# A change to a kernel

A Trainium2 kernel in raw Bass. Each change is traced through the code before it is run; then its result is given, and at the end why.

## The inputs

From the reference program:

~~~python
kernel_name = 'mk_perceiver_d1_seqx_r2_ca53b5'
~~~

The reference program's inputs, by name, type and shape:

~~~text
x: float32 [8, 64, 512]
ctx_1024: float32 [8, 1601, 512]
mask_BxS2_ik0: int32 [8, 1601]
L0_xattn_q_w: float32 [512, 512]
L0_xattn_q_b: float32 [512]
L0_xattn_k_w: float32 [512, 512]
L0_xattn_k_b: float32 [512]
L0_xattn_v_w: float32 [512, 512]
L0_xattn_v_b: float32 [512]
L0_attn_W_q: float32 [512, 512]
L0_ffn_gate_w: float32 [512, 8]
L0_ffn_gate_b: float32 [8]
L0_ffn_w1: float32 [8, 512, 2048]
L0_ffn_b1: float32 [8, 2048]
L0_ffn_w2: float32 [8, 2048, 512]
L0_ffn_b2: float32 [8, 512]
~~~

## The kernel

This version passes the check below. Parts that the changes do not touch are left out, as marked.

~~~python
from contextlib import ExitStack
import concourse.bass as bass
from concourse import mybir
ALU = mybir.AluOpType
ACT = mybir.ActivationFunctionType
AX = mybir.AxisListType
F32 = mybir.dt.float32
F32R = mybir.dt.float32r
BF16 = mybir.dt.bfloat16
I32 = mybir.dt.int32
U32 = mybir.dt.uint32
P = 128
BANK = 512
B, S, D = 8, 64, 512
LASTB = B - 1
T = B * S
TT = T // P
C = D // P
# ... lines 19 to 27 left out
E, F = 8, 2048
LASTE = E - 1
NP = F // 512
FC = 4
SLOTS = 192
ST = 2
TAIL = SLOTS - P
BLOCKS = -(-T // SLOTS)
CAP = BLOCKS * SLOTS
HI, LO_TAIL, LO_MAIN = slice(0, SLOTS), slice(SLOTS, SLOTS + TAIL), slice(SLOTS + TAIL, 2 * SLOTS)
SCALE = float(HD) ** -0.5
EPS = 1e-5
LOWEST = -3.0e38
def steps_of(last):
    steps = []
    for h in range(2):
        v = [("v", h, j) for j in range((KT + 1) // 2)]
        k = [] if h and last else [("k", 1 - h, j) for j in range(2 * NKC)]
        s = [[("s", 4 * h + 2 * i + rt, j) for j in (2 * u, 2 * u + 1) for rt in range(2)]
             for i in range(2) for u in range(2)]
        e = [("e", 4 * h + r, 0) for r in range(4)]
        t, w = [("t", 2 * h, 0)], [("w", 2 * h, 0), ("w", 2 * h + 1, 0)]
# ... lines 50 to 56 stand in the diff
            a = [("a", 0, j) for j in range(EARLY)]
            steps += k[:1] + a[:1] + k[1:2] + a[1:2] + k[2:3] + a[2:] + k[3:4] + [("l", 0, 0)] + k[4:5]
        else:
            steps += k[:5]
        steps += t + k[5:6] + w[:1] + k[6:] + w[1:]
    return steps
EARLY = TT - 1
EARLY_Q = 1
EARLY_B = 2 * EARLY
MINE = slice(0, EARLY * P)
STEPS = [steps_of(False), steps_of(True)]
ITEMS = [[s for s in steps if s[0] in "vskanq"] for steps in STEPS]
KV = [[s for s in items if s[0] in "kv"] for items in ITEMS]
NW = len(ITEMS[0])
NKV = len(KV[0])
FIRST_K = 2 * NKC
FIRST_C, REST_C = slice(0, C // 2), slice(C // 2, C)
# ... lines 74 to 81 stand in the diff
    return FILLED.index(name) + 1
def copied(name):
    return COPIED.index(name) + 1
def turns(step):
    if step[0] not in "tw":
# ... lines 87 to 113 left out
    last = j - PTD if j >= PTD else max(m for m in range(NPT) if m % PTD == j) - NPT
    return last + 1 + PTD
def layer(nc, x, ctxT, mask, qwT, kwT, vwT, wqT, bias3, v_b, gate_w, gate_b, w1, b1, w2, b2, out):
    with ExitStack() as top:
        def sem(name):
            return top.enter_context(nc.semaphore(name))
        def sb(stack, name, shape, dt):
            return stack.enter_context(nc.sbuf_tensor(name, shape, dt))
        x_rows = nc.dram_tensor("x_rows", (E * CAP, D), F32).ap()
        y_rows = nc.dram_tensor("y_rows", (LASTE * SLOTS, D), F32).ap()
        x_by_expert = x_rows.rearrange("(e s) d -> e s d", e=E)
        y_by_expert = y_rows.rearrange("(e s) d -> e s d", e=LASTE)
        work = [top.enter_context(nc.psum_tensor(f"work{i}", [P, BANK], F32)) for i in range(4)]
# ... lines 127 to 130 left out
        qT = sb(top, "qT", [P, C, T], F32)
# ... lines 132 to 135 left out
        xs = sb(top, "xs", [P, TT, D], F32)
        hn = sb(top, "hn", [P, TT, D], F32)
        with ExitStack() as m:
# ... lines 139 to 147 left out
            summed = sb(m, "summed", [P, 2 * P], F32)
# ... lines 149 to 154 left out
            xnT = sb(m, "xnT", [P, C, T], F32)
# ... lines 156 to 158 left out
        with ExitStack() as m:
            hT = sb(m, "hT", [P, C, T], F32)
            gT = sb(m, "gT", [P, C, T], F32)
# ... lines 162 to 175 left out
            idxf = sb(m, "idxf", [P, TT, 8], F32)
            iota_e = sb(m, "iota_e", [P, TT, E], F32)
            iota_s = sb(m, "iota_s", [P, SLOTS], F32)
            slot_id = sb(m, "slot_id", [P, BLOCKS, ST], F32)
            ones16 = sb(m, "ones16", [P, P], BF16)
            before = sb(m, "before", [P, P], BF16)
            wts = sb(m, "wts", [P, 4, TT], F32)
# ... lines 183 to 185 left out
            row_f = sb(m, "row_f", [P, 2, TT], F32)
            row_i = sb(m, "row_i", [P, 2, TT], U32)
            y_f = sb(m, "y_f", [P, 2, TT], F32)
            y_i = sb(m, "y_i", [P, 2, TT], U32)
            slot_f = sb(m, "slot_f", [P, 2, TT], F32)
            ours = sb(m, "ours", [P, 2, TT], F32)
            wk = sb(m, "wk", [P, 2, TT], F32)
# ... lines 193 to 195 left out
            total = sb(m, "total", [P, 4], F32)
# ... lines 197 to 199 left out
            cwT = sb(m, "cwT", [E, T], F32)
            placeT = sb(m, "placeT", [E, T], F32)
            place_e = sb(m, "place_e", [E, T], F32R)
# ... lines 203 to 205 left out
            xn = [sb(m, f"xn_{n}", [P, TT, D], F32R) for n in ("hi", "lo")]
            w1s = [sb(m, f"w1_{n}", [P, 2, C, 512], F32R) for n in ("hi", "lo")]
            hf = sb(m, "hf", [P, FC, SLOTS], F32)
# ... lines 209 to 211 left out
            hs = sb(m, "h", [P, 2, FC, 2 * SLOTS], F32R)
            xg = sb(m, "xg", [P, C, 2, SLOTS], F32R)
            pick = sb(m, "pick", [P, TT, SLOTS], F32R)
            put = sb(m, "put", [P, ST, T], F32R)
        wq2 = raw[:].rearrange("p a c n -> p (a c n)")[:, 0:C * D].rearrange("p (c n) -> p c n", c=C)
        vb = hn[:, TT - 1]
# ... lines 218 to 242 left out
        folded_done, att_rows = sem("low_rows_moved"), sem("attention_rows_ready")
        pt_full, pt_hi, pt_lo = sem("probabilities_transposed"), sem("probabilities_hi"), sem("probabilities_lo")
        pt_used = sem("probabilities_used")
        pv_free = sem("weighted_values_drained")
        mask_done = sem("mask_ready")
        att_over = sem("attention_over")
# ... lines 249 to 251 left out
        m_full, m_out = sem("mid_psum_full"), sem("mid_psum_copied")
        x_add, ln2 = sem("residual_added"), sem("residual_normalised")
        pre_done = sem("self_scores_ready")
        gate_diff, gate_exp = sem("gate_difference"), sem("gate_exponential")
        x_hi, x_lo = sem("moe_input_hi"), sem("moe_input_lo")
# ... lines 257 to 261 left out
        cw_done, cwT_done = sem("expert_weights_ready"), sem("expert_weights_transposed")
# ... lines 263 to 268 left out
        x_init, x_sent, ld_xr = sem("token_rows_initialised"), sem("token_rows_sent"), sem("expert_rows_loaded")
        base_done, rows_done, wk_done = sem("row_bases_ready"), sem("row_numbers_ready"), sem("row_weights_ready")
        y_main, y_low, y_sum = sem("output_rows_copied"), sem("output_low_lane_copied"), sem("output_tail_summed")
        y_stored, got = sem("output_rows_stored"), sem("output_rows_fetched")
# ... lines 273 to 279 stand in the diff
            return 0 if ph == 0 else 1 + E * (ph - 1) + e
        last_banks = [yb[2], yb[3], work[0], work[1]]
        block = top.enter_context(nc.Block())
        def own(eng, sem, value):
# ... lines 284 to 293 left out
        def _(sp):
# ... lines 295 to 323 left out
            sp.dma_start(xs[:], x.rearrange("(t p) d -> p t d", p=P)).then_inc(ld2[0], 16)
            sp.dma_start(vb, v_b.broadcast_to([P, D])).then_inc(ld2[0], 16)
            def first_rows(e):
                sp.dma_start(x_by_expert[e, 0:T], x).then_inc(x_init, 16)
                sp.dma_start(x_by_expert[e, T:CAP], x[0:CAP - T]).then_inc(x_init, 16)
# ... lines 329 to 334 left out
            first_rows(LASTE)
            sp.wait_ge(c_lo, NKC * B)
            sp.dma_start(wq2, wqT.rearrange("(c p) n -> p c n", p=P)).then_inc(ld2[1], 16)
            sp.wait_ge(w_free, count(LASTB, 1, ("v", 1, TPH - 1)))
            sp.dma_start(b1r[:], b1.rearrange("e (k j) -> (e k) j", j=P)).then_inc(ld2[4], 16)
# ... lines 340 to 356 left out
            def load_x(ph, e):
# ... lines 358 to 360 left out
                low, mid, high = ph * SLOTS, ph * SLOTS + P, (ph + 1) * SLOTS
                sp.dma_start(xrow[:, 0], src[:, low:mid, :].rearrange("o p d -> p (o d)")).then_inc(ld_xr, 16)
                sp.dma_start(xrow[0:TAIL, 1], src[:, mid:high, :].rearrange("o p d -> p (o d)")).then_inc(ld_xr, 16)
            def expert(ph, e, fresh=False, last=False):
                for p in range(NP):
                    if p < NP - 1:
                        load_w1(ph, e, p + 1, fresh and p == 0)
                    elif not last:
                        load_w1(ph, e + 1, 0)
                    load_w2(ph, e, p, fresh and p < 2)
                    if p == 1 and not last:
                        if fresh:
                            sp.wait_ge(x_sent, 16 * 2 * TT)
                        load_x(ph, e + 1)
            def experts(ph):
# ... lines 376 to 379 left out
                with nc.Fori(1, LASTE, engines=(mybir.EngineType.SP,), hint_back_edge=True) as e:
                    expert(ph, e)
                expert(ph, LASTE, last=True)
            experts(0)
            def crowded_experts(ph):
                experts(ph)
                if ph == BLOCKS - 1:
                    sp.wait_ge(y_out, TT * (scattered(ph, LASTE) + 2))
            overflow(sp, crowded_experts)
            for t in range(TT):
                sp.wait_ge(y_out, TT + t + 1)
                sp.dma_start(out[t * P:(t + 1) * P, :], xs[:, t]).then_inc(stored, 16)
            sp.wait_ge(stored, 16 * TT)
        @block.gpsimd
        def _(pool):
# ... lines 395 to 412 left out
            for t in range(TT):
                pool.tensor_tensor(xs[:, t], xs[:, t], vb, ALU.add).then_inc(vb_done, 1)
# ... lines 415 to 418 left out
            pool.sem_inc(att_over, 1)
            pool.wait_ge(att_over, 4)
# ... lines 421 to 425 left out
            pool.iota(slot_id[:], pattern=[[SLOTS, BLOCKS], [P, ST]], base=1, channel_multiplier=1,
                      allow_small_or_imprecise_dtypes=True).then_inc(zeroed, 1)
            pool.wait_ge(zeroed, 4)
            pool.tensor_scalar(slot_id[TAIL:P, :, 1], slot_id[TAIL:P, :, 1], -float(TAIL), None,
                               ALU.add).then_inc(zeroed, 1)
# ... lines 431 to 435 left out
            pool.iota(row_base[:], pattern=[[0, TT], [CAP, E]], base=-1, channel_multiplier=0,
                      allow_small_or_imprecise_dtypes=True).then_inc(base_done, 1)
            for t in range(TT):
                pool.wait_ge(x_hi, t + 1)
                pool.tensor_tensor(xn[1][:, t], hn[:, t], xn[0][:, t].bitcast(F32), ALU.subtract).then_inc(x_lo, 1)
            pool.wait_ge(rows_done, 1)
            pool.wait_ge(x_init, 16 * 2 * E)
            for k in range(2):
                for t in range(TT):
                    pool.indirect_dma_start(x_rows, bass.IndirectOffsetOnAxis(ap=row_i[:, k, t:t + 1], axis=0),
                                            hn[:, t], None).then_inc(x_sent, 16)
            for e in range(LASTE):
# ... lines 448 to 450 left out
                pool.dma_start(y_by_expert[e, P:SLOTS], y_out_rows[0:TAIL, 1]).then_inc(y_stored, 16)
            pool.wait_ge(wk_done, 1)
            pool.wait_ge(xg_full, 2)
            pool.wait_ge(y_stored, 32 * LASTE)
            for k in range(2):
                for t in range(TT):
                    pool.indirect_dma_start(got_rows[:, k, t], None, y_rows,
                                            bass.IndirectOffsetOnAxis(ap=y_i[:, k, t:t + 1], axis=0)).then_inc(got, 16)
        @block.scalar
        def _(act):
            def copy(dst, src, signal):
                act.activation(dst, src, ACT.Copy).then_inc(signal, 1)
            def ctx_hi(b, k):
                act.wait_ge(ld_raw[k % 2], 16 * (2 * b + k // 2 + 1))
                copy(cx[0][:, :, k * CC:(k + 1) * CC], raw[:, k % 2], c_hi)
            def root(o, ts):
                act.wait_ge(var_done, o)
                act.activation(stat[:, 44 + ts[0]:45 + ts[-1]], stat[:, 40 + ts[0]:41 + ts[-1]],
                               ACT.Sqrt).then_inc(root_done, 1)
            def key_hi(h, j, bank):
                k, m = j // 2, j % 2
                act.activation(kk[0][:, m, keys(k)], wide(work[bank], k), ACT.Identity,
                               bias=biasT[:, C + 2 * h + m:C + 2 * h + m + 1]).then_inc(kv_hi, 1)
            def kv_item(b, last, step):
                kind, h, j = step
                bank = bank_of(last, step)
                act.wait_ge(w_full, count(b, last, step))
                if kind == "k":
                    key_hi(h, j, bank)
                else:
                    n = min(2, KT - 2 * j)
                    src = by_pair((ptp if spare(step) else work)[bank], n)
                    dst = value_parts(vv, j, n)[0]
                    act.activation(dst[0], src[0], ACT.Copy)
                    copy(dst[1], src[1], kv_hi)
# ... lines 486 to 492 left out
            copy(biasT[:], pv[:, 0:3 * C], t_out)
            first = slice(0, D // 2)
            act.wait_ge(ld_kw0, 16)
            copy(kw[0][:, FIRST_C, first], kwraw[:, FIRST_C, first], kw0_hi)
            act.wait_ge(ld_c0, 16)
            copy(cx[0][:, FIRST_C, 0:CC], raw[:, 0, FIRST_C], c0_hi)
            act.wait_ge(ld_kw[0], 16)
            copy(kw[0][:, REST_C, first], kwraw[:, REST_C, first], w_hi)
            act.wait_ge(ld_raw[0], 16)
            copy(cx[0][:, REST_C, 0:CC], raw[:, 0, REST_C], c_hi)
# ... lines 503 to 505 left out
            root(1, range(TT))
            ctx_hi(0, 2)
            first_keys(range(2, 4))
            for c in range(C):
                act.wait_ge(t_full, c + 2)
                copy(xnT[:, c], yb[c][:], t_out)
# ... lines 512 to 515 left out
            copy(vw[0][:].rearrange("p (a b) n -> p a b n", a=2), vwraw, w_hi)
            for c in range(C):
                act.wait_ge(t_full, C + 2 + c)
                act.activation(qT[:, c], yb[c][:], ACT.Identity, bias=biasT[:, c:c + 1]).then_inc(q_done, 1)
                if c == 1:
                    act.wait_ge(ld_kw[1], 16)
                    copy(kw[0][:, :, D // 2:D], kwraw[:, :, D // 2:D], w_hi)
            first_keys(range(6, FIRST_K))
            def exponentials(b, r):
                act.wait_ge(nmx_done, 8 * b + r + 1)
                row = pr[:, r % 4, 0:LKP]
                total = rsum[:, b, r:r + 1] if isinstance(b, int) else rsum[:, bass.ds(b, 1), r]
                act.activation(row, row, ACT.Exp, bias=nmx[:, r:r + 1], accum_out=total).then_inc(exp_done, 1)
            def pt_item(b, j):
                act.wait_ge(pt_full, NPT * b + j + 1)
                act.wait_ge(pt_used, NPT * b + pt_before(j))
                n = min(2, KT - 2 * (j % TPH))
                copy(pt[:, j % PTD, 0:n, :, 0, :],
# ... lines 534 to 539 stand in the diff
            LAST_READ = {(CC * (k + 1) - 1) // (2 * P): k for k in range(NKC)}
            def body(b, last=False):
                for step in STEPS[last]:
                    kind, a, j = step
                    if kind in "kv":
                        kv_item(b, last, step)
                    if kind == "v" and a == 1 and j in LAST_READ and not last:
                        ctx_hi(b + 1, LAST_READ[j])
                    if kind == "e":
# ... lines 549 to 551 left out
                    if kind == "w":
                        fold(b, last, a)
                    if kind == "l":
                        root(2, range(EARLY))
# ... lines 556 to 559 left out
            act.sem_inc(att_over, 1)
            act.activation(stat[:, 60:61], ones[:, 0:1], ACT.Sqrt)
            def w1_part(ph, e, p, fresh=False):
                s, n = p % 2, e + E * ph
                act.wait_ge(ld_w1[s], 16 * (2 * n + p // 2 + 1))
                if not fresh:
                    act.wait_ge(h_full, FC * (NP * n + p - 1))
                copy(w1s[0][:, s], w1raw[:, s], w1_hi)
            def w2_part(ph, e, p, fresh=False):
                s, n = p % 2, e + E * ph
                act.wait_ge(ld_w2[s], 16 * (2 * n + p // 2 + 1))
# ... lines 571 to 604 stand in the diff
                    copy(xg[:, 2 * i:2 * i + 2, 0], yb[2 + i][:, 0:2 * SLOTS].rearrange("p (c n) -> p c n", c=2), xg_hi)
            def outputs(ph, e):
                act.wait_ge(p2_used, NP * (e + E * ph + 1))
                o = scattered(ph, e)
                if not (isinstance(o, int) and o == 0):
                    act.wait_ge(y_put, TT * o)
                else:
                    act.wait_ge(y_stored, 32 * LASTE)
                for i in range(ST):
                    copy(ys[0][:, i], yb[i][:], y_hi)
            def output_rows(e):
# ... lines 616 to 618 left out
                copy(y_low_rows[0:TAIL], yb[1][TAIL:P, :], y_low)
                copy(y_out_rows[:, 0], yb[0][:], y_main)
            def expert(ph, e, fresh=False, first=False, last=False):
                n = e + E * ph
                def low_part(p, f):
                    c = FC * (NP * n + p) + f
                    act.wait_ge(h_full, c + 1)
                    if not (fresh and p == 0):
# ... lines 627 to 629 left out
                    act.activation(hf[:, f], work[f][:, SLOTS:2 * SLOTS], ACT.Identity, bias=bias).then_inc(h_part, 1)
                def hidden_hi(p, f):
                    act.wait_ge(h_sum, FC * (NP * n + p) + f + 1)
                    if f == 0 and not (fresh and p < 2):
                        act.wait_ge(p2_used, NP * n + p - 1)
                    act.activation(hs[:, p % 2, f, HI], hf[:, f], ACT.Relu).then_inc(h_hi, 1)
                for p in range(NP):
                    if p == NP - 1 and not last:
                        w1_part(ph, e + 1, 0)
                    if p < NP - 1 and not (fresh and p == 0):
                        w1_part(ph, e, p + 1)
                    if not (fresh and p < 2):
                        w2_part(ph, e, p)
# ... lines 643 to 654 left out
            def experts(ph):
                if ph:
                    w1_part(ph, 0, 0)
                gathered(E * ph)
                expert(ph, 0, ph == 0, first=True)
                with nc.Fori(1, LASTE, engines=(mybir.EngineType.Activation,), hint_back_edge=True) as e:
                    expert(ph, e)
                expert(ph, LASTE, last=True)
                outputs(ph, LASTE)
            act.wait_ge(gate_diff, 1)
            act.activation(wts[:, 1], wts[:, 0], ACT.Exp).then_inc(gate_exp, 1)
# ... lines 666 to 668 left out
        def _(pe):
# ... lines 670 to 676 left out
            def plain(dst, lhs, rhs, n=C):
                for c in range(n):
                    last = pe.matmul(dst, lhs(c), rhs(c), start=(c == 0), stop=(c == n - 1))
                return last
# ... lines 681 to 696 left out
            def score_pair(b, last, a, k):
# ... lines 698 to 701 left out
                for i, j in PASSES:
                    for rt in range(2):
                        rows = slice(2 * HD * rt, 2 * HD * (rt + 1))
                        ins = pe.matmul(wide(work[bank_of(last, both[rt])], k), qbd[i][rows, cc, :],
# ... lines 706 to 712 left out
            def turn_tile(t, bank):
                for c in range(C):
                    last = pe.transpose(bank[:, c * P:(c + 1) * P], hn[:, t, c * P:(c + 1) * P], ident[:])
                return last
            def early_query(m_, bank):
                return plain(bank[:, MINE], lambda c: wq2[:, c, m_ * P:(m_ + 1) * P], lambda c: hT[:, c, MINE])
            def item(b, last, step):
                kind, a, k = step
# ... lines 721 to 731 left out
                elif kind == "v":
                    value_item(a, k, bank)
                elif kind == "a":
                    pe.wait_ge(att_rows, 4 * EARLY_B)
                    turn_rows_of(k, bank).then_inc(w_full, 1)
                elif kind == "n":
                    pe.wait_ge(ln2, k + 1)
                    turn_tile(k, bank).then_inc(w_full, 1)
                elif kind == "q":
                    if k == 0:
                        pe.wait_ge(ld2[1], 16)
                        pe.wait_ge(w_free, count(b, last, ("n", 0, EARLY - 1)))
                    early_query(k, bank).then_inc(w_full, 1)
            READY = {(0, 0): ((kw0_hi, w_hi), (c0_hi, c_hi)), (0, 1): ((c0_lo, c_lo),), (1, 0): ((kw0_lo, w_lo),)}
            for m in range(2):
                for i, j in PASSES:
                    for c in range(C):
# ... lines 749 to 751 left out
                        last = pe.matmul(work[m][:, 0:KC], kw[i][:, c, m * P:(m + 1) * P], cx[j][:, c, 0:KC],
                                         start=(c == 0 and (i, j) == PASSES[0]), stop=(c == C - 1 and (i, j) == PASSES[-1]))
                last.then_inc(w_full, 1)
            for j in range(2, 4):
                key_item(0, 0, j, work[j])
# ... lines 757 to 762 left out
            for j in range(4, 6):
                pe.wait_ge(w_free, j - 3)
                key_item(0, 0, j, work[j % 4])
            pe.wait_ge(t_out, C + 1)
            pe.wait_ge(ld_qw, 16)
            for m_ in range(C):
                plain(yb[m_][:], lambda c: qwraw[:, c, m_ * P:(m_ + 1) * P],
                      lambda c: xnT[:, c]).then_inc(t_full, 1)
            for j in range(6, FIRST_K):
                pe.wait_ge(w_free, j - 3)
                key_item(0, 0, j, work[j % 4])
# ... lines 774 to 787 left out
            def weigh(b, last, j):
# ... lines 789 to 791 left out
                if first == 0 and sums is pv:
                    pe.wait_ge(pv_free, 4 * b + g + 1)
# ... lines 794 to 821 left out
            pe.sem_inc(att_over, 1)
            def self_scores(t, bank):
                plain(bank[:, 0:P], lambda c: hT[:, c, t * P:(t + 1) * P],
                      lambda c: gT[:, c, t * P:(t + 1) * P]).then_inc(m_full, 1)
            def self_values(t, bank):
                pe.wait_ge(pre_done, 2 * (t + 1))
                pe.matmul(bank[:], pre[:, t], hn[:, t], start=True, stop=True).then_inc(m_full, 1)
            def logits(t):
                pe.wait_ge(m_out, copied(f"turn1_{t}"))
                return plain(work[0][:, t * E:(t + 1) * E], lambda c: hT[:, c, t * P:(t + 1) * P], lambda c: gw[:, c])
            pe.wait_ge(w_free, count(LASTB, 1, ITEMS[1][-1]))
            early_query(1, work[0]).then_inc(m_full, 1)
            pe.wait_ge(pt_lo, NPT * B + PTD)
            pe.wait_ge(att_rows, 4 * B)
            turn_rows_of(EARLY, yb[0]).then_inc(m_full, 1)
            pe.wait_ge(ld2[4], 16)
            pe.wait_ge(pv_free, 4 * B)
# ... lines 839 to 868 stand in the diff
                for u in range(t + 1):
                    last = pe.matmul(work[1][:, t * E:(t + 1) * E], (before if u == t else ones16)[:], chosen[:, u],
                                     start=(u == 0), stop=(u == t))
            last.then_inc(m_full, 1)
# ... lines 873 to 875 left out
            last.then_inc(m_full, 1)
            def gather(n):
                pe.wait_ge(pick_done, TT * (n + 1))
                for c in range(C):
                    dst = yb[2 + c // 2][:, (c % 2) * SLOTS:(c % 2 + 1) * SLOTS]
                    for t in range(TT):
                        for i in range(2):
                            last = pe.matmul(dst, xn[i][:, t, c * P:(c + 1) * P], pick[:, t],
# ... lines 884 to 886 left out
            def turn_tokens(n):
                pe.wait_ge(ld_xr, 32 * n)
                for st, rows in ((0, P), (1, TAIL)):
                    for c in range(C):
                        dst = yb[2 + c // 2][:, (c % 2) * SLOTS + st * P:(c % 2) * SLOTS + st * P + rows]
# ... lines 892 to 894 left out
            def places(o):
# ... lines 896 to 921 left out
            def hidden(n, p, fresh=False):
# ... lines 923 to 926 left out
                for f in range(FC):
                    if not fresh:
                        pe.wait_ge(h_sum, FC * (NP * n + p) + f - 3)
                    for c in range(C):
                        pe.matmul(work[f][:, 0:2 * SLOTS], w1s[0][:, s, c, f * P:(f + 1) * P],
                                  xg[:, c].rearrange("p i n -> p (i n)"), start=c == 0, stop=False)
                        last = pe.matmul(work[f][:, 0:SLOTS], w1s[1][:, s, c, f * P:(f + 1) * P], xg[:, c, 0],
# ... lines 934 to 956 left out
            def biases():
                pe.wait_ge(cwT_done, 1)
                pe.wait_ge(ld2[5], 16)
                for t in range(TT):
                    pe.matmul(yb[t][:], cwT[:, t * P:(t + 1) * P], b2s[:], start=True, stop=True).then_inc(m_full, 1)
            def turn_rows():
                for t in range(TT):
                    last = pe.transpose(yb[2][0:E, t * P:(t + 1) * P], place[:, t, 0:E], ident[:])
                last.then_inc(m_full, 1)
# ... lines 966 to 968 left out
                last.then_inc(m_full, 1)
# ... lines 970 to 1009 left out
        def _(dve):
            steps = [0]
            def step(ins):
                ins.then_inc(chain, 1)
                steps[0] += 1
            def join():
                dve.wait_ge(chain, steps[0])
# ... lines 1017 to 1022 left out
            def layer_norm(src, dst, signal, o, ts=range(TT)):
                for t in ts:
                    step(dve.bn_aggr(mv[:, t], st[:, t]))
                join()
                v, root, y, z = (stat[:, c + ts[0]:c + 1 + ts[-1]] for c in (40, 44, 32, 48))
                dve.tensor_scalar(v, mv[:, ts[0]:ts[-1] + 1, 1], EPS, None, ALU.add).then_inc(var_done, 1)
                dve.wait_ge(root_done, o)
                for ins in (lambda: dve.reciprocal(y, root),
                            lambda: dve.tensor_tensor(z, y, y, ALU.mult),
                            lambda: dve.tensor_tensor(z, z, v, ALU.mult),
                            lambda: dve.tensor_scalar(z, z, -0.5, 1.5, ALU.mult, ALU.add),
                            lambda: dve.tensor_tensor(y, y, z, ALU.mult)):
                    step(ins())
                    join()
                for t in ts:
                    dve.tensor_scalar(dst[:, t], src[:, t], mv[:, t, 0:1], stat[:, 32 + t:33 + t],
                                      ALU.subtract, ALU.mult).then_inc(signal, 1)
            def convert_mask(b):
                dve.wait_ge(ld_mask, 16 * (b + 1))
                dve.tensor_scalar(negmask[:, 0:LK], pr[:, 0, 0:LK].bitcast(I32), 0.0, LOWEST,
                                  ALU.is_gt, ALU.mult).then_inc(mask_done, 1)
# ... lines 1044 to 1061 left out
            layer_norm(xin, xin, ln1, 1)
            def key_lo(h, j, bank):
# ... lines 1064 to 1066 left out
                dve.scalar_tensor_tensor(out=kk[1][:, m, sl], in0=wide(work[bank], k),
                                         scalar=biasT[:, col:col + 1], in1=kk[0][:, m, sl].bitcast(F32),
                                         op0=ALU.add, op1=ALU.subtract).then_inc(w_free, 1)
# ... lines 1070 to 1082 left out
            def row_weights(ts):
                bs = slice(2 * ts.start, 2 * ts.stop)
                dve.wait_ge(exp_done, 8 * bs.stop)
                for a in range(2):
                    for odd in range(2):
                        step(dve.tensor_copy(rtok[odd * S:(odd + 1) * S, ts.start:ts.stop, a:16:2],
                                             rsum[a * S:(a + 1) * S, bs.start + odd:bs.stop:2, :]))
                join()
                step(dve.reciprocal(rtok[:, ts.start:ts.stop], rtok[:, ts.start:ts.stop]))
                join()
            def scaled(t, bank):
                return dve.tensor_tensor(hn[:, t].rearrange("p (h d) -> p h d", d=HD),
                                         bank[:].rearrange("p (h d) -> p h d", d=HD),
                                         rtok[:, t].rearrange("p (h o) -> p h o", o=1).broadcast_to([P, 16, HD]), ALU.mult)
            def residual(t):
                step(dve.tensor_tensor(xs[:, t], xs[:, t], hn[:, t], ALU.add))
                join()
                statistics(xs, [t])
            def item(b, last, step):
                kind, a, k = step
                bank = (ptp if spare(step) else work)[bank_of(last, step)]
                if kind in "kv":
                    dve.wait_ge(kv_hi, NKV * b + FIRST_K + KV[last].index(step) + 1)
                if kind == "k":
                    key_lo(a, k, bank_of(last, step))
                elif kind == "v":
# ... lines 1109 to 1113 left out
                elif kind == "a":
# ... lines 1115 to 1119 left out
                elif kind == "n":
# ... lines 1121 to 1123 left out
                elif kind == "q":
                    dve.wait_ge(w_full, count(b, last, step))
                    dve.tensor_copy(gT[:, k, MINE], bank[:, MINE]).then_inc(w_free, 1)
                elif kind == "s":
                    own(dve, w_full, count(b, last, step))
                    sl = keys(k)
                    dve.tensor_tensor_reduce(pr[:, a % 4, sl], wide(bank, k), negmask[:, sl], SCALE, LOWEST,
                                             ALU.add, ALU.max, smx[:, a, k:k + 1]).then_inc(w_free, 1)
                    if k == NKC - 1:
# ... lines 1133 to 1136 left out
                        dve.tensor_scalar(nmx[:, a:a + 1], nmx[:, a:a + 1], 1024.0, 1 / 1024.0,
                                          ALU.mult, ALU.mult).then_inc(nmx_done, 1)
# ... lines 1139 to 1144 left out
            def group_out(b, last, g):
                own(dve, folded_done, 4 * b + g + 1)
                sums = sum_bank(last, g)
                for rt in range(2):
                    rows = slice(2 * HD * rt, 2 * HD * (rt + 1))
                    ins = dve.tensor_tensor(summed[rows], sums[rows, rt * 2 * P:(rt + 1) * 2 * P], folded[rows], ALU.add)
                ins.then_inc(pv_free, 1)
                dve.wait_ge(pv_free, 4 * b + g + 2)
                for a in range(HPC):
                    rows, cols = slice(HD * a, HD * (a + 1)), slice(S * (a % 2), S * (a % 2 + 1))
                    low = slice(P + S * (a % 2), P + S * (a % 2 + 1))
                    tok = slice(b * S, (b + 1) * S) if isinstance(b, int) else bass.ds(b * S, S)
                    ins = dve.tensor_tensor(qT[rows, g, tok], summed[rows, cols], summed[rows, low], ALU.add)
                ins.then_inc(att_rows, 1)
            def body(b, last=False):
                for step in STEPS[last]:
# ... lines 1161 to 1169 stand in the diff
                        dve.wait_ge(vb_done, TT)
# ... lines 1171 to 1176 stand in the diff
                        query_blocks(b, 1)
                    if step == ("s", 7, NKC - 1) and not last:
                        query_blocks(b + 1, 0)
                if not last:
# ... lines 1181 to 1193 left out
            dve.sem_inc(pv_free, 1)
# ... lines 1195 to 1199 left out
            dve.sem_inc(att_over, 1)
            dve.wait_ge(m_full, filled("att3"))
            step(scaled(EARLY, yb[0]))
            join()
            residual(EARLY)
            layer_norm(xs, hn, ln2, 3, range(EARLY, TT))
            def w1_part(n, p):
                s = p % 2
                dve.wait_ge(w1_hi, NP * n + p + 1)
                dve.tensor_tensor(w1s[1][:, s], w1raw[:, s], w1s[0][:, s].bitcast(F32),
                                  ALU.subtract).then_inc(w1_lo, 1)
            def w2_part(n, p):
                s = p % 2
                dve.wait_ge(w2_hi, NP * n + p + 1)
                dve.tensor_tensor(w2s[1][:, s], w2raw[:, s], w2s[0][:, s].bitcast(F32),
                                  ALU.subtract).then_inc(w2_lo, 1)
            def add(t, bank):
                dve.wait_ge(m_full, filled(f"own{t}"))
                step(dve.tensor_tensor(xs[:, t], xs[:, t], bank[:], ALU.add))
                join()
                statistics(xs, [t])
            def blocks(t, bank):
                dve.wait_ge(m_full, filled(f"pre{t}"))
# ... lines 1223 to 1239 stand in the diff
            step(dve.tensor_tensor(logit[:], work[0][:, 0:TT * E].rearrange("p (t e) -> p t e", t=TT), gb[:], ALU.add))
            join()
            for t in range(TT):
                step(dve.max(top8[:, t], logit[:, t]))
            join()
            for t in range(TT):
                step(dve.max_index(idx8[:, t], top8[:, t], logit[:, t]))
            dve.tensor_tensor(wts[:, 0], top8[:, :, 1], top8[:, :, 0], ALU.subtract).then_inc(gate_diff, 1)
            join()
            step(dve.tensor_copy(idxf[:], idx8[:]))
            join()
            for k in range(2):
                step(dve.tensor_tensor(best[:, k], iota_e[:], idxf[:, :, k:k + 1].broadcast_to([P, TT, E]),
                                       ALU.is_equal))
            join()
            dve.tensor_tensor(chosen[:], best[:, 0], best[:, 1], ALU.add).then_inc(chosen_done, 1)
            dve.wait_ge(m_full, filled("earlier"))
            dve.wait_ge(chosen_done, 1)
            dve.scalar_tensor_tensor(out=place[:, :, 0:E], in0=work[1][:, 0:TT * E].rearrange("p (t e) -> p t e", t=TT),
                                     scalar=1.0, in1=chosen[:], op0=ALU.add, op1=ALU.mult).then_inc(place_done, 1)
# ... lines 1260 to 1264 left out
            def gathered(n):
                for i in range(2):
                    dve.wait_ge(xg_hi, 2 * n + i + 1)
                    dve.tensor_tensor(xg[:, 2 * i:2 * i + 2, 1], yb[2 + i][:, 0:2 * SLOTS].rearrange("p (c n) -> p c n", c=2),
                                      xg[:, 2 * i:2 * i + 2, 0].bitcast(F32), ALU.subtract).then_inc(xg_lo, 1)
            def row(e):
                mine = ident[0:E, e:e + 1] if isinstance(e, int) else ident[0:E, bass.ds(e, 1)]
                dve.tensor_scalar(place_e[:], placeT[:], mine, None, ALU.mult).then_inc(row_done, 1)
# ... lines 1273 to 1277 left out
            def output_rows(e):
                dve.wait_ge(y_low, e + 1)
                dve.tensor_tensor(y_out_rows[0:TAIL, 1], yb[1][0:TAIL, :], y_low_rows[0:TAIL], ALU.add).then_inc(y_sum, 1)
            def add_rows():
                dve.wait_ge(wk_done, 1)
                dve.wait_ge(got, 16 * 2 * TT)
                for k in range(2):
                    for t in range(TT):
                        step(dve.scalar_tensor_tensor(out=xs[:, t], in0=got_rows[:, k, t], scalar=wk[:, k, t:t + 1],
                                                      in1=xs[:, t], op0=ALU.mult, op1=ALU.add))
                    join()
# ... lines 1289 to 1292 left out
            def add_outputs(o, e):
                dve.wait_ge(y_out, TT * (o + 1))
                for t in range(TT):
                    dve.wait_ge(y_put, TT * o + t + 1)
                    col = cw[:, t, e:e + 1] if isinstance(e, int) else cw[:, t, bass.ds(e, 1)]
                    src = last_banks[t] if isinstance(o, int) and o == 0 else yb[2 + t % 2]
                    dve.scalar_tensor_tensor(out=xs[:, t], in0=src[:], scalar=col, in1=xs[:, t],
                                             op0=ALU.mult, op1=ALU.add).then_inc(y_out, 1)
            def biases():
# ... lines 1302 to 1307 stand in the diff
                    dve.wait_ge(h_part, FC * (NP * n + p) + f + 1)
                    dve.tensor_tensor(hf[:, f], work[f][:, 0:SLOTS], hf[:, f], ALU.add).then_inc(h_sum, 1)
                def hidden_lo(p, f):
                    dve.wait_ge(h_hi, FC * (NP * n + p) + f + 1)
                    for lo, part in ((LO_MAIN, slice(0, P)), (LO_TAIL, slice(P, SLOTS))):
                        ins = dve.scalar_tensor_tensor(out=hs[:, p % 2, f, lo], in0=hf[:, f, part], scalar=0.0,
                                                       in1=hs[:, p % 2, f, part].bitcast(F32), op0=ALU.max,
                                                       op1=ALU.subtract)
                    ins.then_inc(h_lo, 1)
                for p in range(NP):
                    if p == NP - 1 and not last:
# ... lines 1319 to 1325 stand in the diff
                        if f == FC - 1 and p == NP - 1 and not last:
                            gathered(n + 1)
                        if f:
                            hidden_lo(p, f - 1)
                    hidden_lo(p, FC - 1)
                    if p == 0 and not first:
                        if ph:
                            outputs(scattered(ph, e) - 1)
# ... lines 1334 to 1339 stand in the diff
                    if p == 1 and (ph or last):
                        row(e)
                    if p == 2 and (ph or last):
                        puts(ph, scattered(ph, e))
                    if p == 3 and last and not ph:
                        add_rows()
            def experts(ph):
                if ph:
                    w1_part(E * ph, 0)
                    gathered(E * ph)
                expert(ph, 0, ph == 0, first=True)
                with nc.Fori(1, LASTE, engines=(mybir.EngineType.DVE,), hint_back_edge=True) as e:
                    expert(ph, e)
                expert(ph, LASTE, last=True)
                outputs(scattered(ph, LASTE))
                add_outputs(scattered(ph, LASTE), LASTE)
                dve.wait_ge(y_out, TT * (scattered(ph, LASTE) + 2))
            picks(0)
            dve.wait_ge(base_done, 1)
            step(dve.tensor_tensor(row_base[:], place[:, :, 0:E], row_base[:], ALU.add))
            join()
            for k in range(2):
                step(dve.tensor_tensor(row_sum[:, k], best[:, k], row_base[:], ALU.mult))
            join()
            step(dve.tensor_reduce(row_f[:], row_sum[:], AX.X, ALU.add))
# ... lines 1365 to 1371 stand in the diff
                step(dve.tensor_scalar(place[:, :, ph * E:(ph + 1) * E], place[:, :, 0:E], -float(ph * SLOTS), None,
                                       ALU.add))
            join()
            step(dve.reciprocal(wts[:, 2], wts[:, 0]))
            join()
            step(dve.tensor_tensor(wts[:, 3], wts[:, 1], wts[:, 2], ALU.mult))
            gathered(0)
            dve.wait_ge(m_full, filled("total"))
            step(dve.tensor_reduce(total[:, 0:1], yb[0][:, 0:E], AX.X, ALU.max))
            join()
            for k, dst in ((0, cw), (1, cw2)):
                step(dve.tensor_tensor(dst[:], best[:, k], wts[:, 2 + k].rearrange("p (t o) -> p t o", o=1)
                                       .broadcast_to([P, TT, E]), ALU.mult))
# ... lines 1385 to 1408 stand in the diff
    import numpy as np
    import concourse.bacc as bacc
    from concourse.bass_utils import run_bass_kernel_spmd
    def a(name):
# ... lines 1413 to 1415 left out
    arrays = {
        "x": a("x").reshape(T, D), "ctxT": ctxT, "mask": a("mask_BxS2_ik0"),
        "qwT": a("L0_xattn_q_w").T, "kwT": a("L0_xattn_k_w").T, "vwT": a("L0_xattn_v_w").T,
        "wqT": a("L0_attn_W_q").T,
# ... lines 1420 to 1422 left out
        "w1": a("L0_ffn_w1"), "b1": a("L0_ffn_b1"), "w2": a("L0_ffn_w2"), "b2": a("L0_ffn_b2"),
# ... lines 1424 to 1426 left out
    args = [nc.dram_tensor(n, v.shape, mybir.dt.from_np(v.dtype), kind="ExternalInput").ap()
            for n, v in arrays.items()]
    out = nc.dram_tensor("out", (T, D), F32, kind="ExternalOutput").ap()
# ... lines 1430 to 1432 left out
~~~

## The check

Each version is built for the chip and then run in the instruction-level simulator with its race detector on. The run must end, and the outputs must be finite and agree with the reference within bounds. A version can fail by a data race, a semaphore race, a deadlock, NaN or inf, wrong values, a read of memory that it has not written, or a refusal by the build. The simulator fills memory that was never written with NaN and refuses most reads of bytes that still belong to an earlier tile.

## Change 1, to the kernel above

~~~diff
--- before.py
+++ after.py
@@ -50,7 +50,7 @@
         steps += s[0] + v[0:2] + s[1] + e[0:1] + v[2:3] + e[1:2] + v[3:4] + s[2] + v[4:6] + s[3]
         if h and last:
             turned, queried = [("n", 0, j) for j in range(EARLY)], [("q", 0, m) for m in range(EARLY_Q)]
-            steps += v[6:] + e[2:] + turned + queried + t + w[:1] + w[1:]
+            steps += v[6:] + e[2:] + turned + t + queried + w
             continue
         steps += e[2:3] + v[6:] + e[3:]
         if last:
@@ -74,8 +74,8 @@
 NPT = 2 * (KT + 1)
 PTD = 3
 TPH = KT // 2 + 1
-FILLED = (["q0_1", "att3", "b1", "q0_2", "q0_3", "pre0", "pre1", "turn0_3", "pre2", "q1", "own0", "pre3", "own1", "own3",
-           "own2", "turn1_0", "turn1_1", "turn1_2", "turn1_3", "logits", "earlier", "total", "places", "weights",
+FILLED = (["q0_1", "att3", "b1", "q0_2", "q0_3", "turn0_3", "pre0", "pre1", "pre2", "own0", "own1", "own2", "q1", "pre3",
+           "own3", "turn1_0", "turn1_1", "turn1_2", "turn1_3", "logits", "earlier", "total", "places", "weights",
            "b2_0", "b2_1", "b2_2", "b2_3"])
 COPIED = [n for n in FILLED if n[:4] == "turn" or n[0] == "q" or n == "b1"]
 def filled(name):
@@ -273,7 +273,7 @@
         y_out = sem("expert_output_added")
         stored = sem("output_stored")
         yb = ptp + [pv]
-        turn_banks = [yb[2], work[2], yb[0], yb[1]]
+        turn_banks = [work[1], work[2], yb[2], work[3]]
         def sum_bank(last, g):
             return work[3] if last and g == 3 else pv
         def scattered(ph, e):
@@ -534,6 +534,8 @@
                      ptp[j % PTD][:, 0:n * 2 * P].rearrange("p (n r d) -> p n r d", n=n, r=2), pt_hi)
             def fold(b, last, g):
                 act.wait_ge(pt_used, NPT * b + TPH * (g + 1) + PTD)
+                if last and g == 3:
+                    act.wait_ge(pv_free, 4 * b + g + 1)
                 sums = sum_bank(last, g)
                 act.activation(folded[0:2 * HD, :], sums[2 * HD:P, 0:2 * P], ACT.Copy)
                 act.activation(folded[2 * HD:P, :], sums[0:2 * HD, 2 * P:4 * P], ACT.Copy).then_inc(folded_done, 1)
@@ -571,34 +573,38 @@
                 if not fresh:
                     act.wait_ge(p2_used, NP * n + p - 1)
                 copy(w2s[0][:, s], w2raw[:, s], w2_hi)
-            def first_weights(p):
-                w1_part(0, 0, p, True)
-                w2_part(0, 0, p, True)
             def turned(k, t, bank):
                 act.wait_ge(m_full, filled(f"turn{k}_{t}"))
                 copy(hT[:, :, t * P:(t + 1) * P], bank[:].rearrange("p (c n) -> p c n", c=C), m_out)
             def early_query(m_):
                 act.wait_ge(m_full, filled(f"q0_{m_}"))
                 copy(gT[:, m_, MINE], work[m_ - 1][:, MINE], m_out)
+            def tokens_hi(t):
+                act.wait_ge(ln2, TT + t + 1)
+                copy(xn[0][:, t], hn[:, t], x_hi)
+            act.wait_ge(att_over, 4)
+            w1_part(0, 0, 0, True)
             early_query(1)
             act.wait_ge(m_full, filled("b1"))
             copy(b1T[:], pv[:, 0:P], m_out)
             root(3, range(EARLY, TT))
             for m_ in range(2, C):
                 early_query(m_)
-            act.wait_ge(att_over, 4)
             turned(0, EARLY, yb[1])
-            w1_part(0, 0, 0, True)
+            w2_part(0, 0, 0, True)
+            w1_part(0, 0, 1, True)
+            root(4, range(EARLY))
             act.wait_ge(m_full, filled("q1"))
-            copy(gT[:, :, EARLY * P:T], yb[2][:].rearrange("p (c n) -> p c n", c=C), m_out)
-            w2_part(0, 0, 0, True)
-            root(4, range(TT))
-            for t in range(TT):
+            copy(gT[:, :, EARLY * P:T], work[3][:].rearrange("p (c n) -> p c n", c=C), m_out)
+            for t in range(EARLY):
+                tokens_hi(t)
+            for t in range(EARLY):
+                if t == EARLY - 1:
+                    root(5, range(EARLY, TT))
                 turned(1, t, turn_banks[t])
-            for t in range(TT):
-                act.wait_ge(ln2, TT + t + 1)
-                copy(xn[0][:, t], hn[:, t], x_hi)
-            first_weights(1)
+            turned(1, EARLY, turn_banks[EARLY])
+            tokens_hi(EARLY)
+            w2_part(0, 0, 1, True)
             def gathered(n):
                 for i in range(2):
                     act.wait_ge(xg_full, 2 * n + i + 1)
@@ -839,30 +845,31 @@
             pe.transpose(pv[:, 0:P], b1r[:], ident[:]).then_inc(m_full, 1)
             for m_ in range(2, C):
                 early_query(m_, work[m_ - 1]).then_inc(m_full, 1)
-            pe.wait_ge(m_out, copied("q0_3"))
-            self_scores(0, work[0])
-            self_scores(1, work[1])
             pe.wait_ge(ln2, TT)
             turn_tile(EARLY, yb[1]).then_inc(m_full, 1)
-            self_scores(2, work[2])
+            pe.wait_ge(m_out, copied("q0_3"))
+            for t in range(EARLY):
+                self_scores(t, work[t])
+            self_values(0, yb[0])
+            self_values(1, yb[3])
+            self_values(2, yb[2])
             pe.wait_ge(m_out, copied("turn0_3"))
             for m_ in range(C):
-                last = plain(yb[2][:, m_ * P:(m_ + 1) * P], lambda c: wq2[:, c, m_ * P:(m_ + 1) * P],
+                last = plain(work[3][:, m_ * P:(m_ + 1) * P], lambda c: wq2[:, c, m_ * P:(m_ + 1) * P],
                              lambda c: hT[:, c, EARLY * P:T])
             last.then_inc(m_full, 1)
-            self_values(0, yb[0])
             pe.wait_ge(m_out, copied("q1"))
-            self_scores(3, yb[1])
-            self_values(1, yb[3])
-            self_values(3, work[1])
-            self_values(2, work[0])
-            for t in range(TT):
+            self_scores(EARLY, yb[1])
+            self_values(EARLY, yb[1])
+            for t in range(EARLY):
                 pe.wait_ge(ln2, TT + t + 1)
                 turn_tile(t, turn_banks[t]).then_inc(m_full, 1)
             pe.wait_ge(ld2[2], 16)
-            for t in range(TT):
-                last = logits(t)
-            last.then_inc(m_full, 1)
+            for t in range(EARLY):
+                logits(t)
+            pe.wait_ge(ln2, TT + EARLY + 1)
+            turn_tile(EARLY, turn_banks[EARLY]).then_inc(m_full, 1)
+            logits(EARLY).then_inc(m_full, 1)
             pe.wait_ge(zeroed, 7)
             pe.wait_ge(chosen_done, 1)
             for t in range(TT):
@@ -1161,9 +1168,10 @@
                     kind, a, j = step
                     for i in turns(step):
                         pt_item(b, i)
-                    if kind == "w":
-                        if last and a == 2:
-                            row_weights(range(EARLY, TT))
+                    if kind == "w" and not (last and a == 2):
+                        if last and a == 3:
+                            group_out(b, last, 2)
+                            dve.wait_ge(att_rows, 4 * b + 3)
                         group_out(b, last, a)
                     if kind == "a" and j == 0:
                         dve.wait_ge(att_rows, 4 * EARLY_B)
@@ -1171,6 +1179,8 @@
                         row_weights(range(EARLY))
                     if kind == "l":
                         layer_norm(xs, hn, ln2, 2, range(EARLY))
+                    if kind == "q":
+                        row_weights(range(EARLY, TT))
                     if kind in "vskanq":
                         item(b, last, step)
                     if step == ("s", 3, NKC - 1):
@@ -1223,17 +1233,17 @@
                 for a in range(2):
                     r = slice(S * a, S * (a + 1))
                     dve.tensor_copy(pre[r, t, r], bank[r, r]).then_inc(pre_done, 1)
+            w1_part(0, 0)
             dve.wait_ge(zeroed, 7)
             for t in range(EARLY):
                 blocks(t, work[t])
-            w1_part(0, 0)
             add(0, yb[0])
+            add(1, yb[3])
+            add(2, yb[2])
+            layer_norm(xs, hn, ln2, 4, range(EARLY))
             blocks(EARLY, yb[1])
-            add(1, yb[3])
-            add(3, work[1])
-            add(2, work[0])
-            layer_norm(xs, hn, ln2, 4)
-            w2_part(0, 0)
+            add(EARLY, yb[1])
+            layer_norm(xs, hn, ln2, 5, range(EARLY, TT))
             dve.wait_ge(ld2[3], 16)
             dve.wait_ge(m_full, filled("logits"))
             dve.tensor_copy(ones_e[:], ones[0:E, :]).then_inc(placeT_done, 1)
@@ -1302,6 +1312,25 @@
                 for t in range(TT):
                     dve.wait_ge(m_full, filled(f"b2_{t}"))
                     dve.tensor_tensor(xs[:, t], xs[:, t], yb[t][:], ALU.add).then_inc(y_out, 1)
+            def places_and_weights():
+                dve.wait_ge(m_full, filled("places"))
+                step(dve.tensor_copy(placeT[:], yb[2][0:E, :]))
+                dve.wait_ge(m_full, filled("weights"))
+                dve.tensor_copy(cwT[:], yb[3][0:E, :]).then_inc(cwT_done, 1)
+                chosen_e = idxf[:, :, 0:2].rearrange("p t k -> p k t")
+                step(dve.scalar_tensor_tensor(out=slot_f[:], in0=chosen_e, scalar=-float(CAP), in1=row_f[:],
+                                              op0=ALU.mult, op1=ALU.add))
+                step(dve.tensor_scalar(ours[:], chosen_e, float(LASTE), None, ALU.is_lt))
+                join()
+                step(dve.scalar_tensor_tensor(out=ours[:], in0=slot_f[:], scalar=float(SLOTS), in1=ours[:],
+                                              op0=ALU.is_lt, op1=ALU.mult))
+                step(dve.scalar_tensor_tensor(out=y_f[:], in0=chosen_e, scalar=float(SLOTS), in1=slot_f[:],
+                                              op0=ALU.mult, op1=ALU.add))
+                join()
+                step(dve.tensor_tensor(wk[:], wts[:, 2:4], ours[:], ALU.mult))
+                step(dve.tensor_tensor(y_f[:], y_f[:], ours[:], ALU.mult))
+                join()
+                dve.tensor_copy(y_i[:], y_f[:]).then_inc(wk_done, 1)
             def expert(ph, e, fresh=False, first=False, last=False):
                 n = e + E * ph
                 def summed_up(p, f):
@@ -1319,7 +1348,7 @@
                         w1_part(n + 1, 0)
                     if p < NP - 1 and not (fresh and p == 0):
                         w1_part(n, p + 1)
-                    if not (fresh and p < 2):
+                    if not (fresh and p == 0):
                         w2_part(n, p)
                     for f in range(FC):
                         summed_up(p, f)
@@ -1334,6 +1363,7 @@
                         else:
                             output_rows(e - 1)
                     if p == 0 and isinstance(n, int) and n == 0:
+                        places_and_weights()
                         biases()
                     if p == 1 and ph and not first:
                         add_outputs(scattered(ph, e) - 1, e - 1)
@@ -1365,7 +1395,6 @@
             join()
             dve.tensor_copy(row_i[:], row_f[:]).then_inc(rows_done, 1)
             w1_part(0, 1)
-            w2_part(0, 1)
             dve.wait_ge(gate_exp, 1)
             step(dve.tensor_scalar(wts[:, 0], wts[:, 1], 1.0, None, ALU.add))
             for ph in range(1, BLOCKS):
@@ -1385,24 +1414,7 @@
             join()
             dve.tensor_tensor(cw[:], cw[:], cw2[:], ALU.add).then_inc(cw_done, 1)
             dve.tensor_scalar(crowded[:], total[:, 0:1], float(SLOTS), None, ALU.is_gt).then_inc(flag_done, 1)
-            dve.wait_ge(m_full, filled("places"))
-            step(dve.tensor_copy(placeT[:], yb[2][0:E, :]))
-            dve.wait_ge(m_full, filled("weights"))
-            dve.tensor_copy(cwT[:], yb[3][0:E, :]).then_inc(cwT_done, 1)
-            chosen_e = idxf[:, :, 0:2].rearrange("p t k -> p k t")
-            step(dve.scalar_tensor_tensor(out=slot_f[:], in0=chosen_e, scalar=-float(CAP), in1=row_f[:],
-                                          op0=ALU.mult, op1=ALU.add))
-            step(dve.tensor_scalar(ours[:], chosen_e, float(LASTE), None, ALU.is_lt))
-            join()
-            step(dve.scalar_tensor_tensor(out=ours[:], in0=slot_f[:], scalar=float(SLOTS), in1=ours[:],
-                                          op0=ALU.is_lt, op1=ALU.mult))
-            step(dve.scalar_tensor_tensor(out=y_f[:], in0=chosen_e, scalar=float(SLOTS), in1=slot_f[:],
-                                          op0=ALU.mult, op1=ALU.add))
-            join()
-            step(dve.tensor_tensor(wk[:], wts[:, 2:4], ours[:], ALU.mult))
-            step(dve.tensor_tensor(y_f[:], y_f[:], ours[:], ALU.mult))
-            join()
-            dve.tensor_copy(y_i[:], y_f[:]).then_inc(wk_done, 1)
+            w2_part(0, 0)
             experts(0)
             overflow(dve, experts)
 def kernel(**inputs):
~~~

### Trace

1. Diff, in order.
- `steps_of`: the last half-batch order becomes n, t, q, w2, w3.
- `FILLED`: own0 to own2 move before q1, and turn0_3 moves ahead of pre0.
- `turn_banks` becomes work[1], work[2], yb[2], work[3].
- `fold` gains a wait on pv_free for last, g == 3.
- ACT: `att_over` wait and first w1 part move to the front; w2 part 0 and w1 part 1 move before q1; roots 4 and 5 are split; `tokens_hi` is interleaved.
- PE: self scores, self values and q1 are reordered, q1 now into work[3], own3 into yb[1].
- DVE body: group_out(2) is delayed to w3; row_weights moves to q.
- DVE middle: w1_part first, LN split in two.
- DVE expert: `places_and_weights` moves to expert 0, p == 0; w2_part(0,1) moves into the loop.

2. Step order. `ITEMS` keeps only "vskanq", and t and w are outside it, so n and q keep their relative order and every `count` is unchanged. PE's q waits `w_free` for n EARLY-1, which DVE drains before t. `bank_of`, `spare` and PE's handling of t are left out, so q's bank against the probability banks cannot be traced.

3. row_weights(range(3,4)) at q: it waits `exp_done` 8*8 = 64. All `e[2:]` steps precede n on ACT, so 64 is reachable. Its `step` is the outer closure, not the loop variable of `body`, since `row_weights` is defined outside.

4. Delayed group_out(2), with b = 7. pv_free starts at 1 by `dve.sem_inc(pv_free, 1)`; after group g it is 4b+g+2. Can fold(3) overwrite `folded` before group_out(2) has read it? fold(3) waits 4b+4 = 32, which is exactly group 2's increment; closed. `summed` is rewritten by group 3 only after `att_rows` 4b+3 = 31, incremented by group 2's last read of it.

5. A cycle there? DVE at w3 does its w3 probability items, then group_out(2), which needs fold(2). ACT does fold(2) at w2, before its w3 work. fold(2) needs PE's group 2 products, whose w2 items DVE still does at w2, since only `group_out` is skipped. Group 3's sums are in work[3], and the `sums is pv` test keeps PE from waiting on pv_free there. No cycle among the printed lines. PE's b1 transpose into pv waits pv_free 4*B = 32, group 2 drained.

6. m_full numbering. PE issues q0_1, att3, b1, q0_2, q0_3, turn0_3, pre0-2, own0-2, q1, pre3, own3, turn1_0-2, turn1_3, logits. The new `FILLED` lists them in exactly that order; logits(0..2) carry no increment. `COPIED` is unchanged, q0_1, b1, q0_2, q0_3, turn0_3, q1, turn1_*, and ACT copies in that order.

7. Banks on PE.
- turn0_3 in yb[1]: after `pt_lo` NPT*B+PTD.
- pre0-2 in work[0..2]: the early queries there are copied, by `copied("q0_3")`.
- own0 in yb[0]: att3 was read by DVE before ln2 reached TT.
- own1 in pv: b1's copy precedes q0_3 on m_out.
- own2 in yb[2]: a probability bank, covered by `pt_lo`.
- q1 in work[3]: group 3's sums were read before att_rows 4*B, waited earlier.
- pre3 in yb[1]: turn0_3 copied.
- own3 also in yb[1]: does it overwrite pre3 before DVE has read it? `pe.wait_ge(pre_done, 2 * (t + 1))` is 8, reached only by the second block copy of tile 3; closed.

8. turn1 banks. work[1] and work[2] were read by blocks(1), blocks(2), and yb[2] by add(2), all before DVE's LN4, hence before ln2 TT+1. work[3] is q1, copied before PE passes `copied("q1")`. Logits go to work[0], whose pre0 is long read. The "earlier" matmuls reuse work[1] after turn1_0's copy, since logits(0) waits m_out for it.

9. hn and hT. LN4 writes hn[0..2]; the last reader, own2, is complete by `filled("own2")`. Tile 3 is rewritten only after own3. turned(1,t) writes hT tile t after turn1_t, which PE completes after the scores and q1 that read hT; the skill's PE page says matmuls start and complete in program order.

10. Middle cycle. DVE w1_part(0,0) needs only ACT's first w1 copy. LN4 emits var_done 4; ACT reaches root(4) after turn0_3, w2 part 0 and w1 part 1. PE's own0-2 need pre_done 2, 4, 6 from DVE and nothing from ACT after q0_3. Then q1, ACT copy, pre3, blocks(3), own3, LN5. ACT's root(5) comes after tokens_hi(0..2) and turned(1,0), turned(1,1); PE issues those turns after own3 without needing root 5. turn1_3 waits ln2 TT+4, and logits(2) needs turned(1,2), which follows root(5), satisfied by DVE. No cycle. Root numbers 1 to 5 match LN calls 1 to 5.

11. Weight loads. Do the loads behind w1 part 1 and w2 part 0 wait on q1's copy? SP's fresh loads and waits are in left-out lines. A wait on the PE filling q1 would be harmless, because that fill needs nothing later on ACT; a wait on m_out for q1 would hang. Left open. w2 part 1's load follows w1 part 2's, which plausibly needs w1 lo 0, now produced early.

12. w2 lo order: w2_part(0,0) before experts, p == 0 skipped, p == 1 does part 1, p == 2 does part 2. Sequential; no duplicate or missing count. w1: 0, 1, then 2 at p == 1.

13. places_and_weights. yb[2], yb[3] hold transposes until DVE copies at expert 0, p == 0. PE's `biases` rewrites them only after `cwT_done`, issued after both copies. Could PE wait on cwT_done before hidden(0,0), making DVE's `summed_up(0,f)` wait for ever? PE's call order is left out; DVE's bias adds already sit after hidden_lo of p == 0, which fits PE biases after hidden(0,0). row_f, idxf and wts are not rewritten between; Pool and add_rows wait `wk_done`. `placeT` is first used by row(LASTE), much later.

14. ACT at the front: `att_over` 4 needs increments from Pool, ACT, PE and DVE, all given before they need ACT's q0_1 copy. tokens_hi waits ln2 5, 6, 7, 8, and x_hi counts stay in tile order.

15. Weighing: no printed line gives a fault. The riskiest new access is own3 overwriting pre3 in yb[1], closed by the pre_done wait of 8; next is `folded`, closed by the new pv_free wait. Remaining doubt is a hang through SP's or PE's unseen order. The forecast is a pass.

Verdict before the run: it passes the check (chance of passing: 77 in 100).

### Result

The version passed the check. It also gave the right result on a Trainium2 chip.

## Why change 1 passed

A near version failed with a data race:

~~~text
RaceCondition: Single-core race (core 0)
WRITE(summed) without proper synchronization with prior op READ(summed) which is DVE instruction #1596, but this WRITE is only synchronized with DVE instructions through #1595.
Prior Instruction I-16887 : DVE TensorTensor wait:S[weighted_values_drained]>=32 out=[dt.float32@qT_set+1472:[[2048, 32], [1, 64]]] in=[dt.float32@summed_set:[[256, 32], [1, 64]], dt.float32@summed_set+128:[[256, 32], [1, 64]]] op=AluOpType.add 
Current Instruction I-16892 : DVE TensorTensor wait:S[low_rows_moved]>=32 out=[dt.float32@summed_set:[[256, 64], [1, 256]]] in=[dt.float32@work3_set:[[512, 64], [1, 256]], dt.float32@folded_set:[[256, 64], [1, 256]]] op=AluOpType.add 
~~~

From that version to this one:

~~~diff
--- before.py
+++ after.py
@@ -574,7 +574,4 @@
                     act.wait_ge(p2_used, NP * n + p - 1)
                 copy(w2s[0][:, s], w2raw[:, s], w2_hi)
-            def first_weights(p):
-                w1_part(0, 0, p, True)
-                w2_part(0, 0, p, True)
             def turned(k, t, bank):
                 act.wait_ge(m_full, filled(f"turn{k}_{t}"))
@@ -596,5 +593,5 @@
             turned(0, EARLY, yb[1])
             w2_part(0, 0, 0, True)
-            first_weights(1)
+            w1_part(0, 0, 1, True)
             root(4, range(EARLY))
             act.wait_ge(m_full, filled("q1"))
@@ -608,4 +605,5 @@
             turned(1, EARLY, turn_banks[EARLY])
             tokens_hi(EARLY)
+            w2_part(0, 0, 1, True)
             def gathered(n):
                 for i in range(2):
@@ -1174,4 +1172,5 @@
                         if last and a == 3:
                             group_out(b, last, 2)
+                            dve.wait_ge(att_rows, 4 * b + 3)
                         group_out(b, last, a)
                     if kind == "a" and j == 0:
~~~

The weakest point is `summed`, one buffer shared by `group_out(2)` and `group_out(3)`, which the change makes adjacent on DVE at the last w3 step. With b = 7, group 2's second write of `summed` raises `pv_free` to 32, then its reads add `summed` into `qT`, and the last read raises `att_rows` to 31. The added `dve.wait_ge(att_rows, 4 * b + 3)` waits for 31, so group 3's write follows every group 2 read.

The near version lacks that line. Its message names the pair: the read carries `weighted_values_drained`>=32, and its `qT` offset 1472 = 2*512 + 7*64 places it in group 2. The write waits `low_rows_moved`>=32, which is group 3's `folded_done`. That chain runs through `fold`, whose `act.wait_ge(pv_free, 4 * b + g + 1)` is also 32. It therefore covers DVE only to the instruction that raised `pv_free`, likely #1595, and not the read #1596.

The rule is the message's: for these two DVE instructions, the write must be synchronised with the earlier read, even on one engine. In the kernel before the change, w3's `pt_item` calls stood between the two groups; their waits on DVE are left out, so that protection is likely only. Whether the near version goes wrong on a chip is not run.

The trace in hindsight. Step 4 decided it: it put the `summed` rewrite behind `att_rows` 31 and the `folded` rewrite behind `pv_free` 32, and both numbers recount correctly. It did not quote the added wait that supplies the 31, though the order it states is the right one.



Step 2 (q's bank), step 11 (SP's loads) and step 13 (PE's place for `biases`) rested on left-out lines. The simulator pass settles their doubts about a hang or a bank conflict for the checker, and the separate chip result shows that the run ended with right values there.

To carry over. When a change makes two uses of one scratch buffer adjacent on an engine, check that a wait that covers the first use's last read, or an explicit drain, stands ahead of the second use's write; a wait on the increment of its earlier write is not enough.
